# A change to a kernel

A Trainium2 kernel in Tile for eight cores. Each change is traced through the code before it is run; then its result is given, and at the end why.

## The inputs

From the reference program:

~~~python
kernel_name = 'mk_flamingo_gated_d2_seqx_r8_1dc51c'
~~~

The reference program's inputs, by name, type and shape, before any split over the cores:

~~~text
x: bfloat16 [4, 256, 128]
ctx_1024: bfloat16 [4, 256, 128]
g_xattn: bfloat16 [2]
g_ffn: bfloat16 [2]
L0_xattn_Wq: bfloat16 [128, 128]
L0_xattn_Wk: bfloat16 [128, 128]
L0_xattn_Wv: bfloat16 [128, 128]
L0_xattn_gru_wih: bfloat16 [384, 128]
L0_xattn_gru_whh: bfloat16 [384, 128]
L0_xattn_gru_bih: bfloat16 [384]
L0_xattn_gru_bhh: bfloat16 [384]
L0_xattn_slot_norm_w: bfloat16 [128]
L0_xattn_input_norm_w: bfloat16 [128]
L0_ffn_gate_w: bfloat16 [8, 128]
L0_ffn_We: bfloat16 [8, 128, 128]
L1_xattn_Wq: bfloat16 [128, 64]
L1_xattn_bq: bfloat16 [64]
L1_xattn_Wk: bfloat16 [128, 64]
L1_xattn_bk: bfloat16 [64]
L1_xattn_Wv: bfloat16 [128, 64]
L1_xattn_bv: bfloat16 [64]
L1_xattn_Wo: bfloat16 [1024, 128]
L1_xattn_bo: bfloat16 [128]
L1_ffn_W1: bfloat16 [8, 128, 512]
L1_ffn_b1: bfloat16 [8, 512]
L1_ffn_W2: bfloat16 [8, 512, 128]
L1_ffn_b2: bfloat16 [8, 128]
L1_ffn_Wr: bfloat16 [128, 8]
L1_ffn_br: bfloat16 [8]
~~~

## The kernel

This version passes the check below.

~~~python
import concourse.bass as bass
from concourse import mybir
from concourse.masks import make_identity
F32 = mybir.dt.float32
BF = mybir.dt.bfloat16
ALU = mybir.AluOpType
AF = mybir.ActivationFunctionType
AX = mybir.AxisListType
def input_shard_spec():
    return {
        "x": (("core_a", "core_b"), None, None),
        "ctx_1024": (("core_a", "core_b"), None, None),
    }
def bf16_of(v):
    import ml_dtypes
    return float(ml_dtypes.bfloat16(v))
def kernel(tc, ins, outs):
    nc = tc.nc
    V, S, G, PE, SY = nc.vector, nc.scalar, nc.gpsimd, nc.tensor, nc.sync
    out = outs[0]
    with tc.sbuf_pool(name="sb", bufs=1) as sb, tc.psum_pool(name="ps", bufs=1) as ps:
        cnt = [0]
        def T(shape, dt=F32, name=None):
            cnt[0] += 1
            return sb.tile(shape, dt, name=name or f"t{cnt[0]}")
        def P(tag, shape=(128, 512), dt=F32):
            cnt[0] += 1
            return ps.tile(list(shape), dt, tag=tag, name=f"p{cnt[0]}")
        def row(name):
            return ins[name].rearrange("(o d) -> o d", o=1)
        def col(name):
            return ins[name].rearrange("(d o) -> d o", o=1)
        with tc.manual_schedule():
            xs = T([128, 2, 128], BF, "xs")
            cs = T([128, 2, 128], BF, "cs")
            wk = T([128, 128], BF, "wk")
            wq = T([128, 128], BF, "wq")
            wv = T([128, 128], BF, "wv")
            wih = T([128, 3, 128], BF, "wih")
            whh = T([128, 3, 128], BF, "whh")
            swb = T([128, 2], BF, "swb")
            bn = T([128, 128], BF, "bn")
            gt = T([128, 4], BF, "gt")
            gw = T([8, 128], BF, "gw")
            we = T([128, 8, 128], BF, "we")
            wq1 = T([128, 64], BF, "wq1")
            wk1 = T([128, 64], BF, "wk1")
            wv1 = T([128, 64], BF, "wv1")
            bqkv = T([64, 3], BF, "bqkv")
            wo = T([128, 8, 128], BF, "wo")
            bo0 = T([128, 128], BF, "bo0")
            wr = T([128, 8], BF, "wr")
            br0 = T([128, 8], BF, "br0")
            b14 = T([128, 8, 128], BF, "b14")
            b2 = T([128, 128], BF, "b2")
            w3b = T([128, 128], BF, "w3b")
            w1 = T([128, 8, 512], BF, "w1")
            w2 = T([128, 8, 4, 128], BF, "w2")
            zt = T([128, 256], BF, "zt")
            def warm(n, bank):
                p = P(bank, (128, 256))
                for _ in range(n):
                    PE.matmul(p[:], lhsT=zt[:, 0:128], rhs=zt[:], start=True, stop=True)
            stx = T([128, 9], F32, "stx")
            dum = T([128, 1], F32, "dum")
            dum2 = T([128, 1], F32, "dum2")
            ident = T([128, 128], BF, "ident")
            identf = T([128, 128], F32, "identf")
            mh = T([128, 4], F32, "mh")
            eps2 = T([128, 128], BF, "eps2")
            half0 = T([128, 128], BF, "half0")
            one0 = T([128, 128], BF, "one0")
            ones2 = T([128, 2], BF, "ones2")
            ghb = T([128, 384], BF, "ghb")
            blk = T([128, 4, 128], BF, "blk")
            ehi = bf16_of(1e-6)
            SY.dma_start(out=xs[:], in_=ins["x"][0].rearrange("(p t) d -> p t d", t=2))
            S.dma_start(out=cs[:], in_=ins["ctx_1024"][0].rearrange("(p t) d -> p t d", t=2))
            V.memset(zt[:], 0.0)
            V.memset(ident[:], 1.0)
            warm(1, "s0")
            halft = PE.snap((PE.partition_id() % 2) * 128)
            warm(6, "s0")
            halfv = V.snap(V.partition_id() % 2)
            G.affine_select(out=ident[:], in_=ident[:], compare_op=ALU.is_equal, fill=0.0, base=0, pattern=[[-1, 128]], channel_multiplier=1)
            G.memset(dum[:], 0.0)
            G.memset(mh[:], -0.5)
            G.dma_start(out=swb[:, 0:1], in_=col("L0_xattn_slot_norm_w"))
            SY.dma_start(out=wk[:], in_=ins["L0_xattn_Wk"][:, :])
            S.dma_start(out=wq[:], in_=ins["L0_xattn_Wq"][:, :])
            SY.dma_start(out=swb[:, 1:2], in_=col("L0_xattn_input_norm_w"))
            S.dma_start(out=wv[:], in_=ins["L0_xattn_Wv"][:, :])
            SY.dma_start(out=wih[:], in_=ins["L0_xattn_gru_wih"].rearrange("(t p) d -> p t d", p=128))
            G.dma_start(out=whh[:], in_=ins["L0_xattn_gru_whh"].rearrange("(t p) d -> p t d", p=128))
            S.activation(dum2[:], dum[:], AF.Exp)
            V.memset(ghb[:], 0.0)
            SY.dma_start(out=ghb[0:1, 0:256], in_=row("L0_xattn_gru_bih")[:, 0:256])
            SY.dma_start(out=ghb[32:33, :], in_=row("L0_xattn_gru_bhh"))
            SY.dma_start(out=bn[:], in_=row("L0_xattn_gru_bih")[:, 256:384].broadcast_to([128, 128]))
            SY.dma_start(out=gt[:, 0:2], in_=row("g_xattn").broadcast_to([128, 2]))
            SY.dma_start(out=gt[:, 2:4], in_=row("g_ffn").broadcast_to([128, 2]))
            SY.dma_start(out=we[:], in_=ins["L0_ffn_We"].rearrange("e d m -> d e m"))
            SY.dma_start(out=gw[:], in_=ins["L0_ffn_gate_w"][:, :])
            for i, (w, b) in enumerate((("q", wq1), ("k", wk1), ("v", wv1))):
                SY.dma_start(out=b[:], in_=ins["L1_xattn_W" + w][:, :])
                SY.dma_start(out=bqkv[:, i : i + 1], in_=col("L1_xattn_b" + w))
            SY.dma_start(out=wo[:], in_=ins["L1_xattn_Wo"].rearrange("(j p) d -> p j d", p=128))
            SY.dma_start(out=wr[:], in_=ins["L1_ffn_Wr"][:, :])
            def rpow(o, i):
                n = i.shape[1]
                G.tensor_tensor(o, i, mh[:, 0:n], op=ALU.pow)
            st = T([128, 2, 6], F32, "st")
            mv = T([128, 2, 2], F32, "mv")
            junk = T([128, 256], F32, "junk")
            pv = T([128, 6], F32, "pv")
            pr = T([128, 6], F32, "pr")
            xc = T([128, 2, 128], BF, "xc")
            xcT = T([128, 256], BF, "xcT")
            ctxT = T([128, 256], BF, "ctxT")
            swf = T([128, 2], F32, "swf")
            cen = T([128, 128], BF, "cen")
            m1 = T([128, 128], BF, "m1")
            g = T([128, 256], BF, "g")
            ctxw = T([128, 256], BF, "ctxw")
            wvT = T([128, 128], BF, "wvT")
            vcT = T([128, 256], BF, "vcT")
            wihT = T([128, 384], BF, "wihT")
            vp = T([128, 2, 384], BF, "vp")
            whhT = T([128, 384], BF, "whhT")
            dr = T([128, 2, 128], BF, "dr")
            th = T([128, 4], F32, "th")
            thh = T([128, 2], F32, "thh")
            zc = T([128, 128], BF, "zc")
            Hs = [T([128, 2, 132], F32, f"H{i}") for i in range(3)]
            H = Hs[0][:, :, 0:128]
            sqj = T([128, 132], F32, "sqj")
            HT = T([128, 256], BF, "HT0")
            hh = T([128, 2, 128], F32, "hh")
            for t in range(2):
                V.bn_stats(st[:, t, :], xs[:, t, :])
            pc = P("t0", (128, 2, 128), BF)
            for t in range(2):
                PE.transpose(pc[:, t, :], cs[:, t, :], ident[:])
            for t in range(2):
                V.bn_aggr(mv[:, t, :], st[:, t, :])
            def ttr_c(t):
                V.tensor_tensor_reduce(out=junk[:, t * 128 : t * 128 + 128], in0=cs[:, t, :], in1=cs[:, t, :], scale=1 / 128, scalar=1e-6, op0=ALU.mult, op1=ALU.add, accum_out=pv[:, 4 + t : 5 + t])
            V.tensor_scalar(xc[:, 0, :], xs[:, 0, :], mv[:, 0, 0:1], None, op0=ALU.subtract)
            V.tensor_scalar(pv[:, 0:2], mv[:, :, 1], 1.0 + 1e-6, 1e-11, op0=ALU.mult, op1=ALU.add)
            V.tensor_scalar(pv[:, 2:4], mv[:, :, 1], 0.25, 0.25e-5, op0=ALU.mult, op1=ALU.add)
            G.memset(ones2[:], 1.0)
            rpow(pr[:, 0:4], pv[:, 0:4])
            V.tensor_scalar(xc[:, 1, :], xs[:, 1, :], mv[:, 1, 0:1], None, op0=ALU.subtract)
            ttr_c(0)
            V.tensor_copy(swf[:, 1:2], swb[:, 1:2])
            V.tensor_scalar(ctxw[:], pc[:].rearrange("p a b -> p (a b)"), swf[:, 1:2], None, op0=ALU.mult)
            ttr_c(1)
            V.tensor_scalar(swf[:, 0:1], swb[:, 0:1], 128.0 ** -0.5, None, op0=ALU.mult)
            rpow(pr[:, 4:6], pv[:, 4:6])
            warm(2, "s0")
            pm = P("a0", (128, 128))
            PE.matmul(pm[:], lhsT=wk[:], rhs=wq[:], start=True, stop=True)
            S.copy(m1[:], pm[:])
            S.copy(identf[:], ident[:])
            px = P("t1", (128, 2, 128), BF)
            for t in range(2):
                PE.transpose(px[:, t, :], xc[:, t, :], ident[:])
            S.copy(ctxT[:], pc[:].rearrange("p a b -> p (a b)"))
            V.tensor_copy(xcT[:], px[:].rearrange("p a b -> p (a b)"))
            warm(2, "s0")
            pg = []
            for mt in range(2):
                p = P(("a1", "s1")[mt], (128, 128))
                PE.matmul(p[:], lhsT=m1[:], rhs=ctxw[:, mt * 128 : mt * 128 + 128], start=True, stop=True)
                pg.append(p)
            pwv = P("g0", (128, 128), BF)
            PE.transpose(pwv[:], wv[:], ident[:])
            def row_bcast(rs, tag):
                rp = P(tag, (128, 256))
                for t in range(2):
                    PE.transpose(rp[:, t * 128 : t * 128 + 128], rs[:, t : t + 1].to_broadcast([128, 128]), identf[:])
                return rp
            rp = row_bcast(pr, "g1")
            S.activation(g[:, 0:128], pg[0][:], AF.Copy, scale=swf[:, 0:1])
            S.copy(wvT[:], pwv[:])
            rbc = T([128, 256], F32, "rbc0")
            S.copy(rbc[:], rp[:])
            V.tensor_scalar(g[:, 128:256], pg[1][:], swf[:, 0:1], None, op0=ALU.mult)
            def scores(HT, halves):
                sp = [P(("g" if halves else "s") + str(i), (128, 256)) for i in range(2)]
                if halves:
                    for k in range(2):
                        for mt in range(2):
                            PE.matmul(sp[mt][:, k * 128 : k * 128 + 128], lhsT=g[:, mt * 128 : mt * 128 + 128], rhs=HT[:, k * 128 : k * 128 + 128], start=True, stop=True)
                else:
                    for mt in range(2):
                        PE.matmul(sp[mt][:], lhsT=g[:, mt * 128 : mt * 128 + 128], rhs=HT[:], start=True, stop=True)
                return sp
            for t in range(2):
                V.tensor_scalar(dr[:, t, :], ident[:], pr[:, 2 + t : 3 + t], None, op0=ALU.mult)
            sp = scores(xcT, False)
            pvc = P("a1", (128, 256))
            PE.matmul(pvc[:], lhsT=wvT[:], rhs=ctxw[:], start=True, stop=True)
            ph = P("t1", (128, 2, 128))
            for t in range(2):
                PE.matmul(ph[:, t, :], lhsT=xc[:, t, :], rhs=dr[:, t, :], start=True, stop=True)
            pw = P("a0", (128, 2, 128), BF)
            for t in range(2):
                PE.transpose(pw[:, t, :], wih[:, t, :], ident[:])
            pwn = P("g1", (128, 128), BF)
            PE.transpose(pwn[:], wih[:, 2, :], ident[:])
            S.copy(vcT[:], pvc[:])
            S.copy(HT[:], ph[:].rearrange("p a b -> p (a b)"))
            S.copy(wihT[:, 256:384], pwn[:])
            S.activation(wihT[:, 0:256], pw[:].rearrange("p a b -> p (a b)"), AF.Copy, scale=0.5)
            pwh = P("g0", (128, 3, 128), BF)
            for t in range(3):
                PE.transpose(pwh[:, t, :], whh[:, t, :], ident[:])
            for t in range(2):
                G.tensor_scalar(H[:, t, :], xc[:, t, :], pr[:, 2 + t : 3 + t], 0.0, op0=ALU.mult, op1=ALU.add)
            G.tensor_scalar(hh[:], H, 0.5, 0.0, op0=ALU.mult, op1=ALU.add)
            G.tensor_scalar(cen[:], ident[:], 1.0, -1.0 / 128, op0=ALU.mult, op1=ALU.add)
            G.memset(half0[:], 0.0)
            G.memset(eps2[:], 0.0)
            G.memset(half0[0:1, :], 0.5)
            G.memset(half0[32:33, :], 0.5)
            G.memset(eps2[0:1, :], ehi)
            G.memset(eps2[32:33, :], 1e-6 - ehi)
            G.memset(one0[:], 0.0)
            G.memset(one0[0:1, :], 1.0)
            G.memset(bo0[:], 0.0)
            G.memset(br0[:], 0.0)
            G.memset(b14[:], 0.0)
            for i in (1, 2):
                G.memset(Hs[i][:, 0, 128:129], (128 * 4e-6) ** 0.5)
            G.memset(b2[:], 0.0)
            G.memset(stx[:, 6:8], 0.0)
            G.memset(stx[:, 8:9], 128e-5)
            G.memset(w3b[:], 0.0)
            SY.dma_start(out=bo0[0:1, :], in_=row("L1_xattn_bo"))
            SY.dma_start(out=br0[0:1, :], in_=row("L1_ffn_br"))
            SY.dma_start(out=b14[0:4, :, :], in_=ins["L1_ffn_b1"].rearrange("e (c h) -> c e h", c=4))
            SY.dma_start(out=b2[0:8, :], in_=ins["L1_ffn_b2"][:, :])
            SY.dma_start(out=w1[:], in_=ins["L1_ffn_W1"].rearrange("e d h -> d e h"))
            SY.dma_start(out=w2[:], in_=ins["L1_ffn_W2"].rearrange("e (c p) d -> p e c d", p=128))
            W = {}
            gs = T([8, 1], F32, "gs")
            ident2 = T([128, 64], BF, "ident2")
            W["ident2"] = ident2
            def late_small():
                G.tensor_tensor(ident2[:], ident[:, 0:64], ident[:, 64:128], op=ALU.add)
            def late_pool():
                bf32 = T([64, 3])
                G.tensor_copy(bf32[:], bqkv[:])
                G.tensor_scalar(thh[:, 0:1], th[:, 0:1], 0.25, 0.0, op0=ALU.mult, op1=ALU.add)
                G.tensor_scalar(thh[:, 1:2], th[:, 0:1], -0.5, 0.0, op0=ALU.mult, op1=ALU.add)
                bqb = T([64, 128], BF, "bqb")
                G.tensor_scalar(bqb[:], bqkv[:, 0:1].to_broadcast([64, 128]), 0.125, 0.0, op0=ALU.mult, op1=ALU.add)
                W["bf32"], W["bqb"] = bf32, bqb
                late_small()
            def late_small2():
                gwc = T([8, 128])
                V.scalar_tensor_tensor(gwc[:], gs[:, 0:1].to_broadcast([8, 128]), -1.0 / 128, gw[:], op0=ALU.mult, op1=ALU.add)
                W["gwc"] = gwc
            wec = T([128, 8, 128], BF, "wec")
            wecf = wec[:].rearrange("p e m -> p (e m)")
            W["wecf"] = wecf
            def late_g0():
                wef = we[:].rearrange("p e m -> p (e m)")
                W["pe"] = [P(f"a{i}") for i in range(2)]
                for i in range(2):
                    if i == 1:
                        yield
                    PE.matmul(W["pe"][i][:], lhsT=cen[:], rhs=wef[:, i * 512 : i * 512 + 512], start=True, stop=True)
            def late_e0(pvp):
                V.tensor_copy(wecf[:, 0:512], W["pe"][0][:])
                V.tensor_scalar(vp[:, 0, :], pvp[0][:], pr[:, 4:5], None, op0=ALU.mult)
                S.activation(vp[:, 1, :], pvp[1][:], AF.Copy, scale=pr[:, 5:6])
            def late_g1():
                pk = P("a0")
                for i, w in enumerate((wk1, wv1)):
                    PE.matmul(pk[0:64, i * 256 : i * 256 + 256], lhsT=w[:], rhs=ctxT[:], start=True, stop=True)
                yield
                po = P("a1")
                PE.matmul(po[:, 0:8], lhsT=W["gwc"][:], rhs=identf[0:8, 0:8], start=True, stop=True)
                PE.matmul(po[0:64, 256:384], lhsT=wq1[:], rhs=ident[:], start=True, stop=True)
                for j in range(8):
                    PE.matmul(po[0:64, 128:256], lhsT=W["ident2"][:], rhs=wo[:, j, :], start=j == 0, stop=j == 7)
                W["pk"], W["po"] = pk, po
            kT = T([64, 256], BF, "kT")
            vT = T([64, 256], BF, "vT")
            gwT = T([128, 8], F32, "gwT")
            wos = T([64, 128], BF, "wos")
            wqT = T([64, 128], BF, "wqT")
            ak = T([128, 256], BF, "ak")
            bqk = T([128, 256], F32, "bqk")
            v1 = T([128, 2, 128], BF, "v1")
            def late_kv(i, dst):
                S.activation(dst[:], W["pk"][0:64, i * 256 : i * 256 + 256], AF.Identity, bias=W["bf32"][:, i + 1 : i + 2])
            def late_e1():
                po = W["po"]
                late_kv(0, kT)
                qs = T([64, 1])
                V.tensor_reduce(qs[:], po[0:64, 256:384], axis=AX.X, op=ALU.add)
                V.tensor_copy(gwT[:], po[:, 0:8])
                V.tensor_scalar(qs[:], qs[:], 1.0 / 128, None, op0=ALU.mult)
                V.tensor_copy(wos[:], po[0:64, 128:256])
                V.tensor_scalar(wqT[:], po[0:64, 256:384], qs[:, 0:1], 0.125, op0=ALU.subtract, op1=ALU.mult)
            def late_g2():
                pa = P("a0", (128, 2, 256))
                PE.matmul(pa[:, 0, :], lhsT=wqT[:], rhs=kT[:], start=True, stop=True)
                PE.matmul(pa[:, 1, :], lhsT=W["bqb"][:], rhs=kT[:], start=True, stop=True)
                yield
                pb = P("a1", (128, 2, 128))
                for t in range(2):
                    PE.matmul(pb[:, t, :], lhsT=one0[:], rhs=bo0[:], start=True, stop=False)
                    PE.matmul(pb[:, t, :], lhsT=vT[:, t * 128 : t * 128 + 128], rhs=wos[:], start=False, stop=True)
                W["pa"], W["pb"] = pa, pb
            def late_e2():
                S.copy(ak[:], W["pa"][:, 0, :])
                S.copy(bqk[:], W["pa"][:, 1, :])
                S.copy(v1[:], W["pb"][:])
            x1 = T([128, 128], F32, "x1")
            xown = T([128, 128], F32, "xown")
            hx = T([128, 128], F32, "hx")
            rs = None
            for it in range(3):
                last = it == 2
                tiles = [0] if last else [0, 1]
                nt = len(tiles)
                if it > 0:
                    ss = T([128, 2], F32, f"ss{it}")
                    rs = T([128, 2], F32, f"rs{it}")
                    S.activation(sqj[:, 0:129], Hs[it][:, 0, 0:129], AF.Square, scale=128.0 ** -0.5, accum_out=ss[:, 0:1])
                    V.tensor_tensor_reduce(out=junk[:, 0:128], in0=H[:, 1, :], in1=H[:, 1, :], scale=1 / 128, scalar=4e-6, op0=ALU.mult, op1=ALU.add, accum_out=ss[:, 1:2])
                    G.memset(sqj[:, 0:1], 0.0)
                    rpow(rs[:], ss[:])
                    if not last:
                        G.tensor_scalar(hh[:], H, 0.5, 0.0, op0=ALU.mult, op1=ALU.add)
                        late_pool()
                    HT = T([128, 256], BF, f"HT{it}")
                    for t in range(2):
                        p = P(f"t{t}", (128, 128))
                        PE.transpose(p[:], H[:, t, :], identf[:])
                        S.copy(HT[:, t * 128 : t * 128 + 128], p[:])
                    scp = scores(HT, True)
                    sp = [T([128, 256], F32, f"sp{it}{i}") for i in range(2)]
                    for i in range(2):
                        S.copy(sp[i][:], scp[i][:])
                    if it == 1:
                        late_e0(pvp)
                    else:
                        Hown = T([128, 128], F32, "Hown")
                        V.tensor_copy(Hown[:], H[:, bass.ds(halfv, 1), :].rearrange("p a b -> p (a b)"))
                        V.tensor_copy(xown[:], xs[:, bass.ds(halfv, 1), :].rearrange("p a b -> p (a b)"))
                        V.tensor_scalar(hx[:], Hown[:], thh[:, 0:1], None, op0=ALU.mult)
                        late_e1()
                    V.tensor_copy(junk[:, 0:1], sp[0][:, 0:1])
                    warm((3, 2, 0)[it], "t1")
                    rbc = row_bcast(rs, "t0")
                def own(ap, t):
                    return ap[:, bass.ds(halft, 128)] if last else ap[:, t * 128 : t * 128 + 128]
                ssb = T([128, 2, 256], F32, f"ssb{it}")
                E = T([128, 2, 256], BF, f"E{it}")
                sm = T([128, 2], F32, f"sm{it}")
                rb = T([128, 2], BF, f"rb{it}")
                mx = T([128, 2], F32, f"mx{it}")
                nmx = T([128, 2], F32, f"nmx{it}")
                v2 = T([128, 2, 384], BF, f"v2{it}")
                for mt in range(2):
                    V.tensor_tensor_reduce(out=ssb[:, mt, :], in0=sp[mt][:], in1=rbc[:], scale=pr[:, 4 + mt : 5 + mt], scalar=-3.0e38, op0=ALU.mult, op1=ALU.max, accum_out=mx[:, mt : mt + 1])
                    if mt == 0 and it > 0:
                        S.mul(nmx[:, 0:1], mx[:, 0:1], -1.0)
                    else:
                        V.tensor_scalar(nmx[:, mt : mt + 1], mx[:, mt : mt + 1], -1.0, None, op0=ALU.mult)
                    S.activation(E[:, mt, :], ssb[:, mt, :], AF.Exp, bias=nmx[:, mt : mt + 1], accum_out=sm[:, mt : mt + 1])
                if it == 1:
                    V.tensor_reduce(gs[:], gw[:], axis=AX.X, op=ALU.add)
                if it == 0:
                    S.activation(th[:], gt[:], AF.Tanh)
                    V.tensor_scalar(whhT[:], pwh[:].rearrange("p a b -> p (a b)"), 0.25, None, op0=ALU.mult)
                    pvp = []
                    for t in range(2):
                        p = P(f"s{t}", (128, 384))
                        PE.matmul(p[:], lhsT=vcT[:, t * 128 : t * 128 + 128], rhs=wihT[:], start=True, stop=True)
                        pvp.append(p)
                ghp = []
                for t in tiles:
                    p = P("a1" if last else f"a{t}", (128, 384))
                    PE.matmul(p[:], lhsT=half0[:], rhs=ghb[:], start=True, stop=False)
                    ghp.append(p)
                for t in tiles:
                    PE.matmul(ghp[t][:], lhsT=own(HT, t), rhs=whhT[:], start=False, stop=True)
                if it == 0:
                    gxp = [[(P(f"g{t}", (128, 256)), 0, 256)] for t in tiles]
                else:
                    gxp = [[(P(f"{b}{t}", (128, 128)), k * 128, k * 128 + 128) for k, b in enumerate("gs")] for t in tiles]
                def gate_in(t, k):
                    if it == 0:
                        return gxp[t][0][0][:, k * 128 : k * 128 + 128]
                    return gxp[t][k][0][:]
                den = P("t0", (128, 2))
                PE.matmul(den[:], lhsT=eps2[:], rhs=ones2[:], start=True, stop=False)
                if it > 0:
                    warm(5, "t1")
                ghz = T([128, 2, 256], BF, f"ghz{it}")
                ghn = T([128, 2, 128], BF, f"ghn{it}")
                def gh_evict():
                    for t in tiles:
                        S.copy(ghz[:, t, :], ghp[t][:, 0:256])
                    for t in tiles:
                        S.copy(ghn[:, t, :], ghp[t][:, 256:384])
                    if last:
                        late_kv(1, vT)
                rd = T([128, 2], F32, f"rd{it}")
                dd = T([128, 2, 128], BF, f"dd{it}")
                def dens(mt):
                    for t in tiles:
                        PE.matmul(den[:, t : t + 1], lhsT=own(E[:, mt, :], t), rhs=rb[:, mt : mt + 1], start=False, stop=mt == 1 and t == tiles[-1])
                gxn = {}
                def gxn_mm(t):
                    gxn[t] = P(("t1", "t0")[t], (128, 128))
                    PE.matmul(gxn[t][:], lhsT=dd[:, t, :], rhs=bn[:], start=True, stop=False)
                    PE.matmul(gxn[t][:], lhsT=dd[:, t, :], rhs=ghn[:, t, :], start=False, stop=False)
                    for mt in range(2):
                        PE.matmul(gxn[t][:], lhsT=own(E[:, mt, :], t), rhs=v2[:, mt, 256:384], start=False, stop=False)
                rbf = T([128, 2], F32, f"rbf{it}")
                for mt in range(2):
                    if it == 0:
                        V.reciprocal(rbf[:, mt : mt + 1], sm[:, mt : mt + 1])
                    with nc.allow_low_precision(reason="bf16 matmul operand"):
                        V.reciprocal(rb[:, mt : mt + 1], sm[:, mt : mt + 1])
                    if it == 0 and mt == 0:
                        rcb = T([128, 1], F32, "rcb")
                        V.tensor_tensor(rcb[:], pr[:, 4:5], rbf[:, 0:1], op=ALU.mult)
                        S.activation(v2[:, 0, 0:256], pvp[0][:, 0:256], AF.Copy, scale=rcb[:, 0:1])
                        V.tensor_copy(junk[:, 0:1], pvp[1][:, 0:1])
                    elif it == 0:
                        V.tensor_scalar(v2[:, mt, 0:256], pvp[mt][:, 0:256], pr[:, 4 + mt : 5 + mt], rbf[:, mt : mt + 1], op0=ALU.mult, op1=ALU.mult)
                    else:
                        V.tensor_scalar(v2[:, mt, :], vp[:, mt, :], rb[:, mt : mt + 1], None, op0=ALU.mult)
                gh_evict()
                dens(0)
                dens(1)
                for t in tiles:
                    V.tensor_scalar(dd[:, t, :], ident[:], den[:, t : t + 1], None, op0=ALU.mult)
                    if t == 0:
                        V.reciprocal(rd[:, 0:nt], den[:, 0:nt])
                    for o, a, b in gxp[t]:
                        PE.matmul(o[:], lhsT=own(E[:, 0, :], t), rhs=v2[:, 0, a:b], start=True, stop=False)
                for t in tiles:
                    for o, a, b in gxp[t]:
                        PE.matmul(o[:], lhsT=own(E[:, 1, :], t), rhs=v2[:, 1, a:b], start=False, stop=False)
                    for o, a, b in gxp[t]:
                        PE.matmul(o[:], lhsT=dd[:, t, :], rhs=ghz[:, t, a:b], start=False, stop=True)
                if it == 0:
                    for mt in range(2):
                        V.tensor_scalar(v2[:, mt, 256:384], pvp[mt][:, 256:384], pr[:, 4 + mt : 5 + mt], rbf[:, mt : mt + 1], op0=ALU.mult, op1=ALU.mult)
                for t in tiles:
                    gxn_mm(t)
                if it == 1:
                    late_small2()
                late = (late_g0, late_g1, late_g2)[it]()
                if last:
                    next(late)
                tz = T([128, 2, 256], F32, f"tz{it}")
                tr = T([128, 2, 128], BF, f"tr{it}")
                zH = T([128, 2, 128], F32, f"zH{it}")
                zz = T([128, 2, 128], F32, f"zz{it}")
                nn = T([128, 2, 128], BF, f"nn{it}")
                zn = T([128, 2, 128], BF, f"zn{it}")
                tt = T([128, 2, 128], BF, f"tt{it}")
                mm = T([128, 2, 128], BF, f"mm{it}")
                for k in range(2):
                    for t in tiles:
                        sl = slice(k * 128, k * 128 + 128)
                        S.activation((tr[:, t, :], tz[:, t, sl])[k], gate_in(t, k), AF.Tanh, scale=rd[:, t : t + 1])
                for t in tiles:
                    V.tensor_tensor(tt[:, t, :], tr[:, t, :], ghn[:, t, :], op=ALU.mult)
                for t in tiles:
                    PE.matmul(gxn[t][:], lhsT=dd[:, t, :], rhs=tt[:, t, :], start=False, stop=True)
                    S.activation(nn[:, t, :], gxn[t][:], AF.Tanh, scale=rd[:, t : t + 1])
                for _ in late:
                    pass
                if it == 0:
                    S.copy(wecf[:, 512:1024], W["pe"][1][:])
                if last:
                    late_e2()
                    V.scalar_tensor_tensor(zz[:, 0, :], tz[:, 0, 128:256], 1.0, hx[:], op0=ALU.add, op1=ALU.mult)
                    V.tensor_scalar(zc[:], tz[:, 0, 128:256], 1.0, thh[:, 1:2], op0=ALU.subtract, op1=ALU.mult)
                    V.tensor_tensor(zH[:, 0, :], zz[:, 0, :], xown[:], op=ALU.add)
                    V.tensor_tensor(mm[:, 0, :], zc[:], nn[:, 0, :], op=ALU.mult)
                    px1 = P("s1", (128, 128))
                    PE.matmul(px1[:], lhsT=zH[:, 0, :], rhs=identf[:], start=True, stop=False)
                    PE.matmul(px1[:], lhsT=mm[:, 0, :], rhs=ident[:], start=False, stop=True)
                    V.tensor_tensor(x1[:], mm[:, 0, :], zH[:, 0, :], op=ALU.add)
                else:
                    G.tensor_scalar(zn[:, 1, :], tz[:, 1, 128:256], 1.0, -1.0, op0=ALU.mult, op1=ALU.add)
                    V.tensor_scalar(zn[:, 0, :], tz[:, 0, 128:256], 1.0, None, op0=ALU.subtract)
                    for t in tiles:
                        V.scalar_tensor_tensor(zH[:, t, :], tz[:, t, 128:256], 1.0, hh[:, t, :], op0=ALU.add, op1=ALU.mult)
                    Hn = Hs[it + 1][:, :, 0:128]
                    for t in tiles:
                        V.tensor_tensor(mm[:, t, :], zn[:, t, :], nn[:, t, :], op=ALU.mult)
                        if t == 0:
                            V.tensor_copy(junk[:, 0:1], zn[:, 1, 0:1])
                    for t in tiles:
                        V.tensor_tensor(Hn[:, t, :], zH[:, t, :], mm[:, t, :], op=ALU.subtract)
                    H = Hn
                    if it == 0:
                        G.memset(blk[:], 1.0)
                    if it == 1:
                        G.affine_select(out=blk[:], in_=blk[:], compare_op=ALU.is_equal, fill=0.0, base=0, pattern=[[-1, 4], [0, 128]], channel_multiplier=1)
            ec = T([128, 1], F32, "ec")
            G.memset(ec[:], 2.718281828459045)
            blkf = blk[:].rearrange("p c t -> p (c t)")
            def stats(x, name):
                mv = T([128, 2], F32, name + "m")
                r = T([128, 1], F32, name + "r")
                V.bn_stats(stx[:, 0:6], x[:])
                V.bn_aggr(mv[:], stx[:])
                rpow(r[:], mv[:, 1:2])
                return mv[:, 0:1], r
            p = px1
            warm(3, "s0")
            _, r1 = stats(x1, "l1")
            f1 = T([128, 1], F32, "f1")
            G.tensor_tensor(f1[:], r1[:], th[:, 2:3], op=ALU.mult)
            x1Tf = T([128, 128], F32, "x1Tf")
            S.copy(x1Tf[:], p[:])
            x1Tb = T([128, 128], BF, "x1Tb")
            S.copy(x1Tb[:], p[:])
            lgp = P("t1", (128, 8))
            PE.matmul(lgp[:], lhsT=x1Tf[:], rhs=gwT[:], start=True, stop=True)
            yp = []
            cuts = ((0, 256, "g0"), (256, 640, "g1"), (640, 1024, "s0"))
            for a, b, tag in cuts:
                p = P(tag)
                PE.matmul(p[:, 0 : b - a], lhsT=x1Tb[:], rhs=wecf[:, a:b], start=True, stop=True)
                yp.append(p)
            ys = T([128, 8, 128], BF, "ys")
            ysf = ys[:].rearrange("p e m -> p (e m)")
            m8 = T([128, 8], F32, "m8")
            d0 = T([128, 8], F32, "d0")
            e0 = T([128, 8], F32, "e0")
            me = T([128, 8], F32, "me")
            sw0 = T([128, 1], F32, "sw0")
            V.max(m8[:], lgp[:])
            V.tensor_scalar(d0[:], lgp[:], m8[:, 0:1], None, op0=ALU.subtract)
            S.copy(ysf[:, 0:256], yp[0][:, 0:256])
            S.copy(dum2[:], r1[:])
            S.activation(e0[:], d0[:], AF.Exp, scale=r1[:, 0:1])
            V.tensor_copy(ysf[:, 256:640], yp[1][:, 0:384])
            V.scalar_tensor_tensor(me[:], lgp[:], m8[:, 1:2], e0[:], op0=ALU.is_ge, op1=ALU.mult, accum_out=sw0[:])
            S.copy(ysf[:, 640:1024], yp[2][:, 0:384])
            warm(6, "a0")
            dg = T([128, 8, 128], BF, "dg")
            p = P("t0", (128, 128))
            rw0 = T([128, 1], F32, "rw0")
            for e in (0, 4, 1, 2, 5, 3, 6, 7):
                if e == 3:
                    V.reciprocal(rw0[:], sw0[:])
                if e < 4:
                    V.tensor_scalar(dg[:, e, :], ident[:], me[:, e : e + 1], None, op0=ALU.mult)
                elif e < 6:
                    G.tensor_scalar(dg[:, e, :], ident[:], me[:, e : e + 1], 0.0, op0=ALU.mult, op1=ALU.add)
                else:
                    S.activation(dg[:, e, :], ident[:], AF.Copy, scale=me[:, e : e + 1])
            for i, e in enumerate((0, 6, 1, 4, 2, 7, 5, 3)):
                PE.matmul(p[:], lhsT=dg[:, e, :], rhs=ys[:, e, :], start=i == 0, stop=i == 7)
            fac0 = T([128, 1], F32, "fac0")
            V.tensor_tensor(fac0[:], rw0[:], f1[:], op=ALU.mult)
            x2 = T([128, 128], F32, "x2")
            V.scalar_tensor_tensor(x2[:], p[:], fac0[:, 0:1], x1[:], op0=ALU.mult, op1=ALU.add)
            warm(2, "a0")
            p = P("t0", (128, 128))
            PE.transpose(p[:], x2[:], identf[:])
            warm(2, "a0")
            _, r2v = stats(x2, "l2")
            x2T = T([128, 128], BF, "x2T")
            S.copy(x2T[:], p[:])
            p = P("s0", (128, 256))
            PE.matmul(p[:], lhsT=x2T[:], rhs=ak[:], start=True, stop=True)
            pw1 = P("a1")
            PE.matmul(pw1[:], lhsT=cen[:], rhs=w1[:, 0, :], start=True, stop=True)
            w1c = T([128, 512], BF, "w1c")
            pb1 = P("g1", (128, 1))
            PE.matmul(pb1[:], lhsT=b14[:, 7, :], rhs=ident[:, 3:4], start=True, stop=True)
            S.copy(w1c[:], pw1[:])
            b17 = T([128, 1], F32, "b17")
            S.copy(b17[:], pb1[:])
            warm(8, "a0")
            s2 = T([128, 256], F32, "s2")
            V.scalar_tensor_tensor(s2[:], p[:], r2v[:, 0:1], bqk[:], op0=ALU.mult, op1=ALU.add)
            nm2 = T([128, 1], F32, "nm2")
            V.tensor_reduce(nm2[:], s2[:], axis=AX.X, op=ALU.max, negate=True)
            pb = T([128, 2, 128], BF, "pb")
            sm2 = T([128, 1], F32, "sm2")
            S.activation(pb[:].rearrange("p a b -> p (a b)"), s2[:], AF.Exp, bias=nm2[:, 0:1], accum_out=sm2[:])
            dum3 = T([128, 1], F32, "dum3")
            S.activation(dum3[:], sm2[:], AF.Gelu)
            pT = T([128, 256], BF, "pT")
            ap_ = P("s1", (128, 128))
            pps = [P(f"t{i}", (128, 128), BF) for i in range(2)]
            for t in range(2):
                PE.transpose(pps[t][:], pb[:, t, :], ident[:])
            hps = {}
            def hbias(e, tag):
                hps[e] = P(tag)
                n = 384 if e == 7 else 512
                PE.matmul(hps[e][:, 0:n], lhsT=b14[:, e, :], rhs=blkf[:, 0:n], start=True, stop=False)
            hbias(0, "a0")
            ra = T([128, 1], F32, "ra")
            V.reciprocal(ra[:], sm2[:])
            for t in range(2):
                V.tensor_copy(pT[:, t * 128 : t * 128 + 128], pps[t][:])
                PE.matmul(ap_[:], lhsT=pT[:, t * 128 : t * 128 + 128], rhs=v1[:, t, :], start=t == 0, stop=t == 1)
            V.tensor_tensor(ra[:], ra[:], th[:, 1:2], op=ALU.mult)
            x3 = T([128, 128], F32, "x3")
            V.scalar_tensor_tensor(x3[:], ap_[:], ra[:, 0:1], x2[:], op0=ALU.mult, op1=ALU.add)
            hbias(1, "a1")
            hbias(2, "g0")
            p3 = P("t0", (128, 128))
            PE.transpose(p3[:], x3[:], identf[:])
            x3T = T([128, 128], BF, "x3T")
            S.copy(x3T[:], p3[:])
            hbias(3, "g1")
            hbias(4, "s0")
            pg0 = [P(f"t{k}", (128, 256)) for k in range(2)]
            for k in range(2):
                PE.matmul(pg0[k][:], lhsT=x3T[:], rhs=w1c[:, k * 256 : k * 256 + 256], start=True, stop=True)
            g0 = [T([128, 2, 128], BF, f"g0h{k}") for k in range(2)]
            S.copy(g0[0][:].rearrange("p a b -> p (a b)"), pg0[0][:])
            hbias(5, "s1")
            m3v, r3 = stats(x3, "l3")
            xc3 = T([128, 128], BF, "xc3")
            V.tensor_scalar(xc3[:], x3[:], m3v, None, op0=ALU.subtract)
            dr3 = T([128, 128], BF, "dr3")
            V.tensor_scalar(dr3[:], ident[:], r3[:, 0:1], None, op0=ALU.mult)
            V.tensor_copy(g0[1][:].rearrange("p a b -> p (a b)"), pg0[1][:])
            p = P("t0", (128, 128))
            PE.matmul(p[:], lhsT=xc3[:], rhs=dr3[:], start=True, stop=True)
            for c in range(4):
                PE.matmul(hps[0][:, c * 128 : c * 128 + 128], lhsT=g0[c // 2][:, c % 2, :], rhs=dr3[:], start=False, stop=c == 3)
            hbias(6, "t1")
            xnT = T([128, 128], BF, "xnT")
            S.copy(xnT[:], p[:])
            lg2 = P("t0", (128, 8))
            def up(e):
                for c in range(4):
                    PE.matmul(hps[e][:, c * 128 : c * 128 + 128], lhsT=w1[:, e, c * 128 : c * 128 + 128], rhs=xnT[:], start=e == 7 and c == 3, stop=c == 3 or (e == 7 and c == 2))
            hTs = {}
            def gelu(e, *cuts):
                if e not in hTs:
                    hTs[e] = T([128, 512], BF, f"hT{e}")
                for a, b in cuts or ((0, 512),):
                    S.activation(hTs[e][:, a:b], hps[e][:, a:b], AF.Gelu, **({"bias": b17[:, 0:1]} if (e, a) == (7, 384) else {}))
            n8 = T([128, 8], F32, "n8")
            d2 = T([128, 1], F32, "d2")
            ed = T([128, 1], F32, "ed")
            k1 = T([128, 8], F32, "k1")
            k2 = T([128, 8], F32, "k2")
            mg = T([128, 8], F32, "mg")
            sw = T([128, 1], F32, "sw")
            rw = T([128, 1], F32, "rw")
            w3 = T([128, 8], F32, "w3")
            w3T = T([128, 128], BF, "w3T")
            gelu(0)
            PE.matmul(lg2[:], lhsT=one0[:], rhs=br0[:], start=True, stop=False)
            PE.matmul(lg2[:], lhsT=xnT[:], rhs=wr[:], start=False, stop=True)
            V.max(n8[:], lg2[:])
            V.tensor_tensor(d2[:], n8[:, 1:2], n8[:, 0:1], op=ALU.subtract)
            G.tensor_tensor(ed[:], ec[:], d2[:], op=ALU.pow)
            V.tensor_scalar(k1[:], lg2[:], n8[:, 0:1], None, op0=ALU.is_ge)
            V.scalar_tensor_tensor(k2[:], lg2[:], n8[:, 1:2], k1[:], op0=ALU.is_ge, op1=ALU.subtract)
            V.scalar_tensor_tensor(mg[:], k2[:], ed[:, 0:1], k1[:], op0=ALU.mult, op1=ALU.add, accum_out=sw[:])
            V.reciprocal(rw[:], sw[:])
            G.tensor_copy(w3b[:, 0:8], mg[:])
            V.tensor_scalar(w3[:], mg[:], rw[:, 0:1], th[:, 3:4], op0=ALU.mult, op1=ALU.mult)
            V.tensor_tensor(rw[:], rw[:], th[:, 3:4], op=ALU.mult)
            ytiles = {}
            def y(e, tag):
                ytiles[e] = P(tag, (128, 128))
                for c in range(4):
                    PE.matmul(ytiles[e][:], lhsT=hTs[e][:, c * 128 : c * 128 + 128], rhs=w2[:, e, c, :], start=c == 0, stop=c == 3)
            acc = {0: x3, 1: None}
            def accum(e):
                a = T([128, 128], F32 if e < 6 else BF, f"x4_{e}")
                k = e % 2
                if acc[k] is None:
                    V.tensor_scalar(a[:], ytiles[e][:], w3[:, e : e + 1], None, op0=ALU.mult)
                else:
                    V.scalar_tensor_tensor(a[:], ytiles[e][:], w3[:, e : e + 1], acc[k][:], op0=ALU.mult, op1=ALU.add)
                acc[k] = a
            up(1)
            gelu(1)
            up(2)
            gelu(2)
            y(0, "a0")
            accum(0)
            up(3)
            gelu(3)
            hbias(7, "t0")
            up(4)
            gelu(4)
            y(1, "a1")
            accum(1)
            up(5)
            pw3 = P("g0", (128, 128), BF)
            PE.transpose(pw3[:], w3b[:], ident[:])
            S.copy(w3T[:], pw3[:])
            gelu(5)
            up(6)
            gelu(6)
            y(2, "g1")
            pb2 = P("g0", (128, 128))
            PE.matmul(pb2[:], lhsT=w3T[:], rhs=b2[:], start=True, stop=True)
            a = T([128, 128], F32, "x4_b")
            V.scalar_tensor_tensor(a[:], pb2[:], rw[:, 0:1], acc[1][:], op0=ALU.mult, op1=ALU.add)
            acc[1] = a
            accum(2)
            up(7)
            gelu(7, (0, 384), (384, 512))
            for e, tag in ((3, "a0"), (4, "s0"), (5, "s1"), (6, "t1"), (7, "a1")):
                y(e, tag)
                accum(e)
            x4 = T([128, 128], BF, "x4")
            V.tensor_tensor(x4[:], acc[0][:], acc[1][:], op=ALU.add)
        every = [sb.tile([32, 8, 128], BF, name=f"every{i}") for i in range(4)]
        with tc.collective(replica_groups=[list(range(8))], shared_outs=[e[:] for e in every], sems=4) as cc:
            for i in range(4):
                cc.remote_dma_broadcast_einops(every[i][:], x4[i * 32 : i * 32 + 32, :], remote_sem=cc.sems[i], repeat="R p f -> S p R f")
            for i in range(4):
                cc.wait_inc(cc.sems[i], 16, acquire=[every[i][:]])
        for i in range(4):
            (SY, G, S, SY)[i].dma_start(out=out[:, i * 64 : i * 64 + 64, :].rearrange("b (p h) f -> p b h f", h=2), in_=every[i][:].rearrange("p (b h) f -> p b h f", h=2))
~~~

## The check

Each version is built for the chip and then run in the instruction-level simulator with its race detector on. The run must end, and the outputs must be finite and agree with the reference within bounds. A version can fail by a data race, a semaphore race, a deadlock, NaN or inf, wrong values, a read of memory that it has not written, or a refusal by the build. The simulator fills memory that was never written with NaN and refuses most reads of bytes that still belong to an earlier tile. Tile gives a tile its slot at its first write; tiles of one tag take their slots in the order in which the code first writes them, while other ready work may be reordered; a deadlock over slots is found when the kernel is built.

## Change 1, to the kernel above

~~~diff
--- before.py
+++ after.py
@@ -275,7 +275,6 @@
             def late_e0(pvp):
                 V.tensor_copy(wecf[:, 0:512], W["pe"][0][:])
                 V.tensor_scalar(vp[:, 0, :], pvp[0][:], pr[:, 4:5], None, op0=ALU.mult)
-                S.activation(vp[:, 1, :], pvp[1][:], AF.Copy, scale=pr[:, 5:6])
             def late_g1():
                 pk = P("a0")
                 for i, w in enumerate((wk1, wv1)):
@@ -299,7 +298,6 @@
                 S.activation(dst[:], W["pk"][0:64, i * 256 : i * 256 + 256], AF.Identity, bias=W["bf32"][:, i + 1 : i + 2])
             def late_e1():
                 po = W["po"]
-                late_kv(0, kT)
                 qs = T([64, 1])
                 V.tensor_reduce(qs[:], po[0:64, 256:384], axis=AX.X, op=ALU.add)
                 V.tensor_copy(gwT[:], po[:, 0:8])
@@ -346,7 +344,7 @@
                     scp = scores(HT, True)
                     sp = [T([128, 256], F32, f"sp{it}{i}") for i in range(2)]
                     for i in range(2):
-                        S.copy(sp[i][:], scp[i][:])
+                        S.activation(sp[i][:], scp[i][:], AF.Copy, scale=pr[:, 4 + i : 5 + i])
                     if it == 1:
                         late_e0(pvp)
                     else:
@@ -368,7 +366,7 @@
                 nmx = T([128, 2], F32, f"nmx{it}")
                 v2 = T([128, 2, 384], BF, f"v2{it}")
                 for mt in range(2):
-                    V.tensor_tensor_reduce(out=ssb[:, mt, :], in0=sp[mt][:], in1=rbc[:], scale=pr[:, 4 + mt : 5 + mt], scalar=-3.0e38, op0=ALU.mult, op1=ALU.max, accum_out=mx[:, mt : mt + 1])
+                    V.tensor_tensor_reduce(out=ssb[:, mt, :], in0=sp[mt][:], in1=rbc[:], scale=1.0 if it else pr[:, 4 + mt : 5 + mt], scalar=-3.0e38, op0=ALU.mult, op1=ALU.max, accum_out=mx[:, mt : mt + 1])
                     if mt == 0 and it > 0:
                         S.mul(nmx[:, 0:1], mx[:, 0:1], -1.0)
                     else:
@@ -406,12 +404,14 @@
                 ghz = T([128, 2, 256], BF, f"ghz{it}")
                 ghn = T([128, 2, 128], BF, f"ghn{it}")
                 def gh_evict():
+                    if it == 1:
+                        S.activation(vp[:, 1, :], pvp[1][:], AF.Copy, scale=pr[:, 5:6])
                     for t in tiles:
                         S.copy(ghz[:, t, :], ghp[t][:, 0:256])
                     for t in tiles:
                         S.copy(ghn[:, t, :], ghp[t][:, 256:384])
                     if last:
-                        late_kv(1, vT)
+                        late_kv(0, kT)
                 rd = T([128, 2], F32, f"rd{it}")
                 dd = T([128, 2, 128], BF, f"dd{it}")
                 def dens(mt):
@@ -475,6 +475,8 @@
                     for t in tiles:
                         sl = slice(k * 128, k * 128 + 128)
                         S.activation((tr[:, t, :], tz[:, t, sl])[k], gate_in(t, k), AF.Tanh, scale=rd[:, t : t + 1])
+                if last:
+                    late_kv(1, vT)
                 for t in tiles:
                     V.tensor_tensor(tt[:, t, :], tr[:, t, :], ghn[:, t, :], op=ALU.mult)
                 for t in tiles:
~~~

### Trace

1. Hunks in order.
 - `late_e0` loses the ScalarE write of `vp[:, 1, :]` (reads `pvp[1]`, PSUM tag `s1`).
 - `late_e1` loses `late_kv(0, kT)` (reads `pk`, tag `a0`).
 - The score copies for `it > 0` become `AF.Copy` with `scale=pr[:, 4 + i : 5 + i]`.
 - The reduce takes `scale=1.0 if it else pr[...]`.
 - `gh_evict` gains the `vp[:, 1, :]` write when `it == 1`, and in the last trip does `late_kv(0, kT)` in place of `late_kv(1, vT)`.
 - After the gate tanh loop, the last trip does `late_kv(1, vT)`.

2. Score scaling. `sp[i]` holds scores with context rows on partitions, because `g[:, mt * 128 : mt * 128 + 128]` is the `lhsT`. The factor `pr[:, 4 + mt]` is per partition [128, 1] fp32. At it=0 `sp` is the raw PSUM pair from `scores(xcT, False)` and the reduce still multiplies by `pr`. At it=1 and it=2 the factor is applied in the copy, then 1.0 in the reduce. It is applied once on each trip. `pr[:, 4:6]` is written by `rpow(pr[:, 4:6], pv[:, 4:6])` long before. ScalarE reading PSUM with a pointer scale is legal: the Trainium skill's ScalarE page gives scale as an immediate or a [128,1] operand. Only rounding changes here.

3. Does `vp[:, 1, :]` still get written before its readers? `vp` is written in two places only: `vp[:, 0, :]` in `late_e0`, called at it=1 by `late_e0(pvp)`, and `vp[:, 1, :]`, now in `gh_evict`. The reader is `V.tensor_scalar(v2[:, mt, :], vp[:, mt, :], rb[:, mt : mt + 1], ...)` in the `else` branch of the `rb` loop.
 - it=0: the branches taken are `it == 0 and mt == 0` and `elif it == 0`; neither touches `vp`. `gh_evict` runs with it=0, so the new line is skipped.
 - it=1, mt=0: reads `vp[:, 0, :]`, written earlier by `late_e0`.
 - it=1, mt=1: reads `vp[:, 1, :]`, 384 bf16 per partition. The definition of `gh_evict` stands above the loop, but the call `gh_evict()` stands below it, just before `dens(0)`. No statement has written these bytes yet.
 - it=2: the read comes after the write, so it would be right.

4. Could ordering save step 3? Dependencies are taken from the order in which the code issues accesses. The later ScalarE write is a write after the VectorE read, so it is made to wait for that read; it is not moved ahead. The tile `vp` already holds its slot from the `vp[:, 0, :]` write, so the read lands in its own second half. `sb` has `bufs=1` and `vp` has its own name, so no earlier write supplies those bytes. They are never-written bytes. The value flows to `v2[:, 1, :]`, then to the gate matmuls and `gxn`, so the whole of it=1 depends on it. This is certain on every schedule.

5. Does `pvp[1]` survive until the moved write? It is on `s1`. At it=1 `scores(HT, True)` uses `g0`/`g1`, and the next `s1` write is the `gxp` matmul after `dens(1)`, which follows `gh_evict()`. The bank still holds `pvp[1]` then.

6. `kT` in the last trip: written in `gh_evict()`, read by `pa` at `next(late)`, which comes later. `vT` is written after the tanh loop and read by `pb`, which is generated after the `yield` at `for _ in late`. Both names are written before use.

7. Slot question: `pa` and `pk` share tag `a0`, one slot. `next(late)` now writes `pa` before `late_kv(1, vT)` has read `pk`. Does this close a cycle? TensorE stops at `pa` until `pk` is released. The release needs ScalarE to reach `late_kv(1, vT)`, behind two tanh activations for t=0. Those need `gate_in(0, 0)` and `gate_in(0, 1)`, whose matmuls, like `gxn_mm(0)`, precede `pa` on TensorE, and `rd`, which VectorE makes from `den`. Nothing ahead of the `vT` read needs `pa` or anything after it. TensorE stalls for a while and then proceeds; no deadlock follows from the printed lines.

8. Weighing. The scaling, the `kT`/`vT` moves and the `a0` reuse hold up. The certain fault is the it=1, mt=1 read of `vp[:, 1, :]`, issued before the only line that writes it. It is met first in execution, as a read of never-written memory; NaN downstream would be its consequence. The forecast is failure by that read.

Verdict before the run: it reads memory that it has not written, or goes out of bounds (chance of passing: 3 in 100).

### Result

The version read memory that it had not written, or went out of bounds.

~~~text
concourse.bass_interp.WorkerFailure: Worker process crashed during simulation: 1 (exit code 1), 2 (exit code 1), 3 (exit code 1), 4 (exit code 1), 5 (exit code 1), 6 (exit code 1), 7 (exit code 1), 8 (exit code 1)
Worker 1 raised RuntimeError: Attempt to read data for sbuf tensor vp_200 (id: 60) accessed memory that's uninitialized
(The other workers' errors are in this exception's `raised`, and on stderr.)
~~~

## Trying a fix

Step 3 found this: `vp_200` (id: 60) in worker 1's message is `vp`, whose half `vp[:, 1, :]` is read before `gh_evict()`. The write must precede the `rb` loop; beside `gs`, after both `Exp` activations, it keeps its changed ScalarE place.

~~~diff
--- before.py
+++ after.py
@@ -375,4 +375,5 @@
                 if it == 1:
                     V.tensor_reduce(gs[:], gw[:], axis=AX.X, op=ALU.add)
+                    S.activation(vp[:, 1, :], pvp[1][:], AF.Copy, scale=pr[:, 5:6])
                 if it == 0:
                     S.activation(th[:], gt[:], AF.Tanh)
@@ -405,6 +406,4 @@
                 ghn = T([128, 2, 128], BF, f"ghn{it}")
                 def gh_evict():
-                    if it == 1:
-                        S.activation(vp[:, 1, :], pvp[1][:], AF.Copy, scale=pr[:, 5:6])
                     for t in tiles:
                         S.copy(ghz[:, t, :], ghp[t][:, 0:256])
~~~

The write now precedes the read at it=1, mt=1, so VectorE waits for it. ScalarE's order stays that of the change, and `pvp[1]` is read before the next write to `s1`. The last trip's reuse of `a0` remains: `pa` waits for `late_kv(1, vT)`, which needs nothing from `pa`, and the failing version was already built. A hidden fault in that trip or a rounding difference in the scores is the remaining risk, and a small one. Chance of passing: 90 in 100.

The patched version passed the check.

The run confirms that the moved line cures the read and that the last trip hides no second fault under the check; the patched version was not run on a chip. The patch adds only the order which that read needs. On ScalarE the write still follows both `Exp` activations and precedes the `ghz` copies, so no part of the change is given up. A line just before the `rb` loop would serve too.

## Why change 1 failed

Tile orders conflicting accesses as the code issues them, and a later write is made to wait for an earlier read of the same bytes; it never supplies the value which that read needs. Before the change, `late_e0(pvp)` wrote both halves of `vp` ahead of the loop.

A chip would be harmed as well (not run): the it=1 update would use whatever bytes SBUF held, since the scaled value projection of the second context tile would not yet exist there.

The trace in hindsight. The forecast was right, by the right cause. Step 3 decided it, by placing the call of `gh_evict()` after the loop that reads `vp[:, 1, :]`; step 4 ruled out any reordering that would save it. Step 7 recounts too: `pk` on `a0` is last read by `late_kv(1, vT)`, and nothing before that needs `pa`. The patched version keeps the score scaling, the `kT`/`vT` moves and the `a0` reuse, so the closings of steps 2, 6 and 7 stand under the check. The reading of `s1` in step 5 is not tested in that exact place, because the patched version issues the read earlier.

To carry over. When a write moves into a helper function without a `yield`, place it at the helper's call, not its definition, and compare that point with the first reader of each slice, on each loop trip, separately.
